# A change to a kernel

A Trainium2 kernel in Tile. Each change is traced through the code before it is run; then its result is given, and at the end why.

## The reference

~~~python
import numpy as np
import jax
import jax.numpy as jnp
def _softmax(x, axis=-1):
    return jax.nn.softmax(x, axis=axis)
def _gelu(x):
    return jax.nn.gelu(x, approximate=True)
def _silu(x):
    return jax.nn.silu(x)
def _sigmoid(x):
    return jax.nn.sigmoid(x)
def _layernorm(x, axis=-1, eps=1e-5):
    m = jnp.mean(x, axis=axis, keepdims=True)
    v = jnp.var(x, axis=axis, keepdims=True)
    return (x - m) / jnp.sqrt(v + eps)
def _scatter_add(tgt, idx, src, axis=0):
    return tgt.at[idx].add(src)
def _segment_sum(src, seg, n):
    return jax.ops.segment_sum(src, seg, n)
kernel_name = 'mk_adj_preln_d2_adj_256_83421f'
def setup_inputs(seed: int = 0):
    np.random.seed(seed)
    _w = jnp.asarray
    def _rec_inputs():
        import jax
        import jax.numpy as jnp
        _gk = jax.random.key(seed)
        x = -0.0005207 + 1.001 * jax.random.normal(jax.random.fold_in(_gk, 1), (8, 2048, 256), jnp.float32)
        _a = jax.random.bernoulli(jax.random.fold_in(_gk, 2), 0.015625, (2048, 2048))
        _a = jnp.logical_or(_a, jnp.swapaxes(_a, -1, -2))
        _a = jnp.logical_or(_a, jnp.eye(2048, dtype=bool))
        adj = _a.astype(jnp.int32)
        return x, adj
    x, adj = _rec_inputs()
    def _L0_gnn_setup():
        import jax, jax.numpy as jnp
        import numpy as np
        import math
        CHUNK = 256
        NUM_HEADS = 4
        EPS = 1e-05
        key = jax.random.key(seed)
        ks = jax.random.split(key, 12)
        B, N, F = (4, 2048, 256)
        x = jax.random.normal(ks[0], (B, N, F), dtype=jnp.float32)
        adj_matrix = jax.random.randint(ks[1], (N, N), 0, 2, dtype=jnp.int32)
        s = 1.0 / math.sqrt(F)
        Wq = jax.random.normal(ks[2], (F, F), dtype=jnp.float32) * s
        bq = jnp.zeros((F,), dtype=jnp.float32)
        Wk = jax.random.normal(ks[3], (F, F), dtype=jnp.float32) * s
        bk = jnp.zeros((F,), dtype=jnp.float32)
        Wv = jax.random.normal(ks[4], (F, F), dtype=jnp.float32) * s
        bv = jnp.zeros((F,), dtype=jnp.float32)
        Wo = jax.random.normal(ks[5], (F, F), dtype=jnp.float32) * s
        bo = jnp.zeros((F,), dtype=jnp.float32)
        gamma = jnp.ones((F,), dtype=jnp.float32)
        beta = jnp.zeros((F,), dtype=jnp.float32)
        return {'x': x, 'adj_matrix': adj_matrix, 'Wq': Wq, 'bq': bq, 'Wk': Wk, 'bk': bk, 'Wv': Wv, 'bv': bv, 'Wo': Wo, 'bo': bo, 'gamma': gamma, 'beta': beta}
    _L0_gnn_all = _L0_gnn_setup()
    _L0_gnn_in = {k: v for k, v in _L0_gnn_all.items() if k in ('Wq', 'bq', 'Wk', 'bk', 'Wv', 'bv', 'Wo', 'bo', 'gamma', 'beta', )}
    del _L0_gnn_all
    def _L1_gnn_setup():
        import jax, jax.numpy as jnp
        import numpy as np
        IN_DIM = 256
        OUT_DIM = 64
        NUM_HEADS = 4
        ALPHA = 0.2
        NEG_INF = -9000000000000000.0
        key = jax.random.key(seed)
        k1, k2, k3, k4 = jax.random.split(key, 4)
        B, N = (4, 2048)
        h = jax.random.normal(k1, (B, N, IN_DIM), dtype=jnp.float32)
        adj = jax.random.randint(k2, (N, N), 0, 2, dtype=jnp.int32)
        W = jax.random.normal(k3, (IN_DIM, NUM_HEADS * OUT_DIM), dtype=jnp.float32) * (1.0 / np.sqrt(IN_DIM))
        a = jax.random.normal(k4, (2 * OUT_DIM,), dtype=jnp.float32) * (1.0 / np.sqrt(2 * OUT_DIM))
        return {'h': h, 'adj': adj, 'W': W, 'a': a}
    _L1_gnn_all = _L1_gnn_setup()
    _L1_gnn_in = {k: v for k, v in _L1_gnn_all.items() if k in ('W', 'a', )}
    del _L1_gnn_all
    return {
        "x": x,
        "adj": adj,
        "L0_gnn_Wq": _L0_gnn_in["Wq"],
        "L0_gnn_bq": _L0_gnn_in["bq"],
        "L0_gnn_Wk": _L0_gnn_in["Wk"],
        "L0_gnn_bk": _L0_gnn_in["bk"],
        "L0_gnn_Wv": _L0_gnn_in["Wv"],
        "L0_gnn_bv": _L0_gnn_in["bv"],
        "L0_gnn_Wo": _L0_gnn_in["Wo"],
        "L0_gnn_bo": _L0_gnn_in["bo"],
        "L0_gnn_gamma": _L0_gnn_in["gamma"],
        "L0_gnn_beta": _L0_gnn_in["beta"],
        "L1_gnn_W": _L1_gnn_in["W"],
        "L1_gnn_a": _L1_gnn_in["a"],
    }
def reference(x, adj, L0_gnn_Wq, L0_gnn_bq, L0_gnn_Wk, L0_gnn_bk, L0_gnn_Wv, L0_gnn_bv, L0_gnn_Wo, L0_gnn_bo, L0_gnn_gamma, L0_gnn_beta, L1_gnn_W, L1_gnn_a):
    import jax
    import jax.numpy as jnp
    def _L0_gnn_ref(x, adj_matrix, Wq, bq, Wk, bk, Wv, bv, Wo, bo, gamma, beta):
        import jax, jax.numpy as jnp
        import numpy as np
        import math
        CHUNK = 256
        NUM_HEADS = 4
        EPS = 1e-05
        B, N, Fin = x.shape
        H = NUM_HEADS
        Dout = Wq.shape[0]
        Dh = Dout // H
        Nc = N // CHUNK
        q = (x @ Wq.T + bq).reshape(B, N, H, Dh).transpose(0, 2, 1, 3)
        k = (x @ Wk.T + bk).reshape(B, N, H, Dh).transpose(0, 2, 1, 3)
        v = (x @ Wv.T + bv).reshape(B, N, H, Dh).transpose(0, 2, 1, 3)
        kc = k.reshape(B, H, Nc, CHUNK, Dh)
        vc = v.reshape(B, H, Nc, CHUNK, Dh)
        scores = jnp.einsum('bhnd,bhjcd->bhnjc', q, kc) / jnp.sqrt(jnp.asarray(Dh, dtype=q.dtype))
        scores = jnp.clip(scores, -10.0, 10.0)
        mask = adj_matrix.reshape(N, Nc, CHUNK)[None, None]
        scores = jnp.where(mask == 0, jnp.asarray(-10.0, scores.dtype), scores)
        attn = jax.nn.softmax(scores, axis=-1)
        ctx = jnp.einsum('bhnjc,bhjcd->bhnd', attn, vc)
        ctx = ctx.transpose(0, 2, 1, 3).reshape(B, N, Dout)
        out = ctx @ Wo.T + bo
        out = out + x
        mu = jnp.mean(out, axis=-1, keepdims=True)
        var = jnp.mean(jnp.square(out - mu), axis=-1, keepdims=True)
        out = (out - mu) * jax.lax.rsqrt(var + EPS) * gamma + beta
        return out
    def _L1_gnn_ref(h, adj, W, a):
        import jax, jax.numpy as jnp
        import numpy as np
        IN_DIM = 256
        OUT_DIM = 64
        NUM_HEADS = 4
        ALPHA = 0.2
        NEG_INF = -9000000000000000.0
        B, N, _ = h.shape
        H, D = (NUM_HEADS, OUT_DIM)
        q = (h @ W).reshape(B, N, H, D)
        a_src, a_dst = (a[:D], a[D:])
        e_src = jnp.einsum('bnhd,d->bnh', q, a_src)
        e_dst = jnp.einsum('bnhd,d->bnh', q, a_dst)
        e = e_src[:, :, None, :] + e_dst[:, None, :, :]
        e = jnp.where(e >= 0, e, ALPHA * e)
        mask = (adj > 0)[None, :, :, None]
        e = jnp.where(mask, e, NEG_INF)
        attn = jax.nn.softmax(e, axis=2)
        h_prime = jnp.einsum('bijh,bjhd->bihd', attn, q)
        return jax.nn.elu(h_prime.reshape(B, N, H * D))
    h = jnp.maximum(_layernorm(x, axis=-1), 0.0)
    x = x + _L0_gnn_ref(h, adj, L0_gnn_Wq, L0_gnn_bq, L0_gnn_Wk, L0_gnn_bk, L0_gnn_Wv, L0_gnn_bv, L0_gnn_Wo, L0_gnn_bo, L0_gnn_gamma, L0_gnn_beta)
    h = jnp.maximum(_layernorm(x, axis=-1), 0.0)
    x = x + _L1_gnn_ref(h, adj, L1_gnn_W, L1_gnn_a)
    return x
_drawn_inputs = setup_inputs
def setup_inputs(seed=0):
    import zlib
    import numpy as np
    out = dict(_drawn_inputs(seed))
    spreads = {'L0_gnn_bq': (0.0, 0.8),
     'L0_gnn_bk': (0.0, 0.8),
     'L0_gnn_bv': (0.0, 0.1),
     'L0_gnn_bo': (0.0, 0.401),
     'L0_gnn_gamma': (1.0, 0.2),
     'L0_gnn_beta': (0.0, 0.1)}
    factors = {'L1_gnn_a': 4.396}
    for name, (base, spread) in spreads.items():
        noise = np.random.default_rng([zlib.crc32(name.encode()), seed]).standard_normal(out[name].shape)
        drawn = base * np.exp(spread * noise) if base else spread * noise
        out[name] = jnp.asarray(drawn.astype(out[name].dtype))
    for name, factor in factors.items():
        out[name] = (out[name] * factor).astype(out[name].dtype)
    return out
~~~

## The kernel

This version passes the check below. Parts that the changes do not touch are left out, as marked.

~~~python
from contextlib import ExitStack
import concourse.bass as bass
import concourse.tile as tile
from concourse import mybir
from concourse.masks import make_identity
from concourse._compat import with_exitstack
F32 = mybir.dt.float32
BF16 = mybir.dt.bfloat16
I32 = mybir.dt.int32
FP8 = mybir.dt.float8e5
AF = mybir.ActivationFunctionType
ALU = mybir.AluOpType
PSUM = bass.MemoryType.PSUM
P = 128
EPS = 1e-5
GONE = -float(2**53)
NEG_MAX = -3.0e38
EDGE = 80.0
FULL = 57344.0
SHIFT = 30.0
def bcast(ap, axis, n):
    ap = ap.unsqueeze(axis)
    shape = list(ap.shape)
    shape[axis] = n
    return ap.broadcast_to(shape)
def mean_rstd(nc, small, mv, n, tag):
    rstd = small.tile([P, n], F32, tag=tag, name=tag)
    nc.vector.tensor_scalar(rstd, mv[:, :, 1], EPS, None, ALU.add)
    nc.scalar.activation(rstd, rstd, AF.Sqrt)
    nc.vector.reciprocal(rstd, rstd)
    return rstd
def row_stats(nc, small, mv, row):
    st = small.tile([P, 6], F32, tag="st", name="st")
    nc.vector.bn_stats(st, row)
    nc.vector.bn_aggr(mv, st)
@with_exitstack
def gnn_layer(ctx, tc, x, adj, Wq, bq, Wk, bk, Wv, bv, Wo, bo, gamma, beta, x1, ident, dram):
    nc = tc.nc
    B, N, F = x.shape
    H = 4
    DH = F // H
    QB = 512
    NQB = N // QB
    NKT = N // P
    NCH = N // 256
    NT = QB // P
    FC = F // P
    const = ctx.enter_context(tc.tile_pool(name="g_const", bufs=1))
    rows = ctx.enter_context(tc.tile_pool(name="g_rows", bufs=6))
    work = ctx.enter_context(tc.tile_pool(name="g_work", bufs=2))
    small = ctx.enter_context(tc.tile_pool(name="g_small", bufs=4))
    ps_big = ctx.enter_context(tc.tile_pool(name="g_ps_big", bufs=2, space=PSUM))
    ps_one = ctx.enter_context(tc.tile_pool(name="g_ps_one", bufs=1, space=PSUM))
    def aux(dtype=F32):
        n = 512 if dtype == F32 else 1024
        return ps_one.tile([P, n], dtype, tag="aux", name="aux")
    ctx.enter_context(tc.manual_schedule())
    identb = const.tile([P, P], BF16, tag="identb", name="identb")
    nc.vector.tensor_copy(identb, ident)
    ones = const.tile([P, 32], F32, tag="ones", name="ones")
    nc.vector.memset(ones, 1.0)
    ones3 = const.tile([3, P], BF16, tag="ones3", name="ones3")
    nc.vector.memset(ones3, 1.0)
    def load_x(b, blk):
        xb = rows.tile([P, NT, F], F32, tag="x", name="x", bufs=3)
        nc.sync.dma_start(
            xb, x[b, blk * QB : (blk + 1) * QB, :].rearrange("(t p) f -> p t f", p=P)
        )
        return xb
    stats = {}
    def ahead(b):
        coming = load_x(b, 0)
        for blk in range(NQB):
            xb = coming
            if blk + 1 < NQB:
                coming = load_x(b, blk + 1)
            yield xb
    def statistics(b):
        mv = small.tile([P, NKT, 2], F32, tag="mv", name="mv", bufs=2)
        for blk, xb in enumerate(ahead(b)):
            if blk == 0:
                yield True
            for t in range(NT):
                row_stats(nc, small, mv[:, blk * NT + t, :], xb[:, t, :])
                if t % 2:
                    yield True
        rstd = small.tile([P, NKT], F32, tag="rstd", name="rstd", bufs=3)
        nc.vector.tensor_scalar(rstd, mv[:, :, 1], EPS, None, ALU.add)
        nc.scalar.activation(rstd, rstd, AF.Sqrt)
        yield True
        nc.vector.reciprocal(rstd, rstd)
        off = small.tile([P, NKT], F32, tag="off", name="off", bufs=3)
        nc.vector.scalar_tensor_tensor(off, mv[:, :, 0], -1.0, rstd, ALU.mult, ALU.mult)
        stats[b] = rstd, off
    wT = {}
    for name, w in (("q", Wq), ("k", Wk), ("v", Wv), ("o", Wo)):
        raw = work.tile([P, FC, F], F32, tag="o", name="w_raw")
        nc.sync.dma_start(raw, w.rearrange("(c p) f -> p c f", p=P))
        if name == "o":
            got = work.tile([P, FC, F], F32, tag="o", name="w_halves")
            for oc in range(FC):
                nc.vector.tensor_copy(
                    got[:, oc, :].rearrange("p (s h d) -> p h s d", s=2, h=H),
                    raw[:, oc, :].rearrange("p (h s d) -> p h s d", s=2, h=H),
                )
            raw = got
        ps = aux().rearrange("p (c f) -> p c f", c=2)
        for oc in range(FC):
# ... lines 109 to 112 left out
        wT[name] = const.tile([P, FC, F], F32, tag=f"w{name}", name=f"w{name}")
        nc.scalar.copy(wT[name], ps)
    bcol = {}
    for name, v in (("q", bq), ("k", bk)):
        bcol[name] = const.tile([P, FC], F32, tag=f"b{name}", name=f"b{name}")
        nc.sync.dma_start(bcol[name], v.rearrange("(c p) -> p c", p=P))
    brow = {}
    for name, v in (("v", bv), ("gamma", gamma), ("beta", beta)):
        brow[name] = const.tile([P, F], F32, tag=f"r{name}", name=f"r{name}")
        nc.sync.dma_start(brow[name], v.partition_broadcast(P))
    rest = work.tile([1, F], F32, tag="o", name="bo")
    nc.sync.dma_start(rest, bo.unsqueeze(0))
    bo_parts = work.tile([1, 3, F], BF16, tag="o", name="bo_parts")
# ... lines 126 to 129 left out
    bo3 = const.tile([3, F], BF16, tag="bo3", name="bo3")
    nc.sync.dma_start(bo3, bo_parts)
    limit = [
        const.tile([P, NKT, QB], FP8, tag=f"limit{qb}", name=f"limit{qb}") for qb in range(NQB)
    ]
    made = []
    def make_limit(qb):
        def load(t, half):
            q0 = qb * QB + t * P
            a = rows.tile([P, 1024], I32, tag="E", name="adj_in", bufs=8)
            nc.sync.dma_start(a, adj[q0 : q0 + P, half * 1024 : (half + 1) * 1024])
            return a
        parts = [(t, half) for t in range(NT) for half in range(2)]
        coming = load(*parts[0])
        yield True
        for k, (t, half) in enumerate(parts):
            a = coming
            if k + 1 < len(parts):
                coming = load(*parts[k + 1])
            m = work.tile([P, 1024], BF16, tag="o", name="mask_in")
            nc.vector.tensor_scalar(m, a, 0.0, 2.0 * EDGE, ALU.not_equal, ALU.mult)
            ps = aux(BF16).rearrange("p (k q) -> p k q", q=P)
            for j in range(8):
                nc.tensor.transpose(ps[:, j, :], m[:, j * P : (j + 1) * P], identb)
            nc.scalar.activation(
                limit[qb][:, half * 8 : (half + 1) * 8, t * P : (t + 1) * P],
                ps, AF.Copy, bias=-EDGE, saturate=False,
            )
            if k + 1 == len(parts):
                made.append(qb)
            yield
    def project(b, qs, ks, vs):
        rstd, off = stats[b]
        def normal(blk, xb, two):
            hs = []
            for t in (2 * two, 2 * two + 1):
                n = blk * NT + t
                h = work.tile([P, F], F32, tag="h", name="h", bufs=4)
                nc.scalar.activation(
                    h, xb[:, t, :], AF.Relu, scale=rstd[:, n : n + 1], bias=off[:, n : n + 1]
                )
                hs.append(h)
            return hs
        for blk, xb in enumerate(ahead(b)):
            while b and here[0] < (b - 1) * NQB * NCH + (NCH, 2 * NCH, 3 * NCH + 2, 4 * NCH - 1)[blk]:
                yield False
            if blk == 0:
                yield True
            hs = normal(blk, xb, 0)
            yield True
            hT = work.tile([P, FC, QB], F32, tag="hT", name="hT", bufs=1)
            for two in range(NT // 2):
                ps = aux().rearrange("p (t c r) -> p c t r", t=2, c=FC)
                for u in range(2):
# ... lines 184 to 187 left out
                nc.scalar.copy(
                    hT[:, :, two * 256 : (two + 1) * 256].rearrange("p c (t r) -> p c t r", t=2), ps
                )
                if two == 0:
                    hs = normal(blk, xb, 1)
                yield
            for name, to in (("q", qs), ("k", ks)):
                r = rows.tile(
                    [P, FC, QB], F32, tag=name, name=f"{name}T", bufs=4 if name == "q" else 6
                )
                for oc in range(FC):
# ... lines 199 to 207 left out
                    nc.scalar.activation(
                        r[:, oc, :], ps, AF.Identity, bias=bcol[name][:, oc : oc + 1]
                    )
                    if oc == FC - 1:
                        to.append(r)
                    yield
            r = rows.tile([P, NT, F], F32, tag="v", name="v")
            for two in range(NT // 2):
                ps = aux().rearrange("p (t f) -> p t f", t=2)
                for u in range(2):
                    t = 2 * two + u
                    for ic in range(FC):
                        nc.tensor.matmul(
# ... lines 221 to 226 left out
                nc.vector.tensor_tensor(
                    r[:, 2 * two : 2 * two + 2, :], ps, bcast(brow["v"], 1, 2), ALU.add
                )
                if two == 1:
                    vs.append(r)
                yield
    def scores(qb, kt, hp, qs, ks):
        ps = ps_big.tile([P, 2, QB], F32, tag="big", name="big")
        for hh in range(2):
            own = slice(hh * DH, (hh + 1) * DH)
            nc.tensor.matmul(
                ps[:, hh, :],
                ks[kt // NT][own, hp, (kt % NT) * P : (kt % NT + 1) * P],
                qs[qb][own, hp, :],
                start=True,
                stop=True,
            )
        e = rows.tile([P, 2, QB], F32, tag="E", name="E", bufs=8)
        nc.vector.scalar_tensor_tensor(
            e, ps, -EDGE, bcast(limit[qb][:, kt, :], 1, 2), ALU.max, ALU.min
        )
        nc.scalar.activation(e, e, AF.Exp, scale=0.125)
        return e
    def weigh(kt, es, vs, both, first):
        for part in range(2):
            for h in range(H):
                mine = slice(h * DH + 32 * part, h * DH + 32 * part + 32)
                nc.tensor.matmul(
                    both[32 * h : 32 * h + 32, part, :],
                    vs[kt // NT][:, kt % NT, mine],
                    es[h // 2][:, h % 2, :],
                    start=first,
                    stop=not first,
                )
    def add_up(es, sums):
        for h in range(H):
            nc.tensor.matmul(
                sums[32 * h : 32 * h + 32, :], ones, es[h // 2][:, h % 2, :], start=True, stop=True
            )
    def evacuate(both, sums):
        c = work.tile([P, 2, QB], F32, tag="c", name="c", bufs=3)
        nc.scalar.copy(c, both)
        s = work.tile([P, QB], F32, tag="s", name="s", bufs=1)
        nc.scalar.copy(s, sums)
        got = small.tile([P, 16], F32, tag="sum", name="sum")
        nc.sync.dma_start(got, s[0:P:32, :].rearrange("h (j i) -> h j i", i=16))
        return c, got
    def invert(got):
        nc.vector.reciprocal(got, got)
        held = dram.tile([H, QB], F32, tag="inv", name="inv", bufs=3)
        nc.sync.dma_start(held.rearrange("h (j i) -> (h j) i", i=16), got)
        return held
    def spread(held):
        r = work.tile([P, QB], F32, tag="r", name="r")
        for h in range(H):
            nc.sync.dma_start(r[32 * h : 32 * h + 32, :], held[h, :].partition_broadcast(32))
        return r
    def accumulate(acc, c, r, first):
        nc.vector.tensor_tensor(acc if first else c, c, bcast(r, 1, 2), ALU.mult)
        if not first:
            nc.gpsimd.tensor_tensor(acc, acc, c, ALU.add)
    def finish(b, qb, acc):
        rstd, off = stats[b]
        xb = load_x(b, qb)
        yield True
        o = work.tile([P, NT, F], F32, tag="o", name="o")
        mv2 = small.tile([P, NT, 2], F32, tag="mv2", name="mv2", bufs=2)
        def residual(two):
            for t in (2 * two, 2 * two + 1):
                n = qb * NT + t
                nc.scalar.activation(
                    o[:, t, :], xb[:, t, :], AF.Relu, scale=rstd[:, n : n + 1], bias=off[:, n : n + 1]
                )
        residual(0)
        yield True
        for two in range(NT // 2):
            ps = aux().rearrange("p (t f) -> p t f", t=2)
            for u in range(2):
                t = 2 * two + u
                for part in range(2):
                    nc.tensor.matmul(
                        ps[:, u, :],
                        acc[:, part, t * P : (t + 1) * P],
                        wT["o"][:, part, :],
                        start=(part == 0),
                        stop=False,
                    )
                nc.tensor.matmul(ps[:, u, :], ones3, bo3, start=False, stop=True)
            mine = o[:, 2 * two : 2 * two + 2, :]
            nc.vector.tensor_tensor(mine, mine, ps, ALU.add)
            if two == 0:
                residual(1)
            yield
            for u in range(2):
                t = 2 * two + u
                row_stats(nc, small, mv2[:, t, :], o[:, t, :])
            if two == 0:
                yield True
        rstd2 = small.tile([P, NT], F32, tag="rstd2", name="rstd2")
        nc.vector.tensor_scalar(rstd2, mv2[:, :, 1], EPS, None, ALU.add)
        nc.scalar.activation(rstd2, rstd2, AF.Sqrt)
        yield True
        nc.vector.reciprocal(rstd2, rstd2)
        for t in range(NT):
            nc.vector.tensor_scalar(
                o[:, t, :], o[:, t, :], mv2[:, t, 0:1], rstd2[:, t : t + 1],
                ALU.subtract, ALU.mult,
            )
        nc.gpsimd.tensor_tensor(o, o, bcast(brow["gamma"], 1, NT), ALU.mult)
        nc.gpsimd.tensor_tensor(o, o, bcast(brow["beta"], 1, NT), ALU.add)
        nc.gpsimd.tensor_tensor(o, o, xb, ALU.add)
        nc.gpsimd.dma_start(
            x1[b][qb * QB : (qb + 1) * QB, :].rearrange("(t p) f -> p t f", p=P), o
        )
        yield True
    aside = []
    here = [0]
    def advance(light=True):
        for steps_of in list(aside):
            got = next(steps_of, aside)
            if got is None or got and not light:
                return True
            if got is True:
                return advance(False) or True
            if got is aside:
                aside.remove(steps_of)
        return False
    def drain(until=lambda: False):
        while not until() and advance():
            pass
    qkv = {}
    def batch(b):
        yield from statistics(b)
        qkv[b] = ([], [], [])
        yield from project(b, *qkv[b])
    steps = [(b, qb, c) for b in range(B) for qb in range(NQB) for c in range(NCH)]
    aside.append(make_limit(0))
    drain()
    aside.append(batch(0))
    accs = {}
    def prepared(step):
        b, qb, c = step
        drain(lambda: qb in made and b in qkv and len(qkv[b][1]) > c // 2)
        qs, ks, _ = qkv[b]
        tiles = []
        for kt in (2 * c, 2 * c + 1):
            tiles.append([scores(qb, kt, hp, qs, ks) for hp in range(2)])
            if len(tiles) < 2:
                yield tiles[0]
        for hp in range(2):
            both = work.tile([P, 2, QB], F32, tag=f"add{hp}", name=f"add{hp}", bufs=1)
            nc.gpsimd.tensor_tensor(both, tiles[0][hp], tiles[1][hp], ALU.add)
            tiles.append(both)
        yield tiles[1]
        yield tiles[2:]
    ready = list(prepared(steps[0]))
    evacuated, inverted, spread_out = [], None, []
    for n in range(len(steps) + 2):
        coming = prepared(steps[n + 1]) if n + 1 < len(steps) else iter(())
        following = []
        here[0] = n
        if n < len(steps):
            b, qb, c = steps[n]
            if b == 0 and c == 0 and qb + 1 < NQB:
                aside.append(make_limit(qb + 1))
            if (qb, c) == (0, 2) and b + 1 < B:
                aside.append(batch(b + 1))
            drain(lambda: len(qkv[b][2]) > c // 2)
            both = ps_one.tile([P, 2, QB], F32, tag="both", name="both")
            sums = ps_one.tile([P, QB], F32, tag="sums", name="sums")
        for k in range(2):
            following += [e for e in (next(coming, None),) if e]
            if n < len(steps):
                weigh(2 * c + k, ready[k], qkv[b][2], both, k == 0)
                if k == 1:
                    add_up(ready[2], sums)
            if k == 1:
                taken = spread_out.pop() if spread_out else None
                if evacuated:
                    step, chunk, got = evacuated.pop()
                    inverted = step, chunk, invert(got)
                if taken:
                    (b0, qb0, c0), chunk, r = taken
                    if c0 == 0:
                        accs[qb0] = work.tile([P, 2, QB], F32, tag="acc", name="acc")
                    accumulate(accs[qb0], chunk, r, c0 == 0)
                    if c0 == NCH - 1:
                        aside.insert(0, finish(b0, qb0, accs[qb0]))
                if n < len(steps):
                    evacuated.append((steps[n], *evacuate(both, sums)))
                if inverted:
                    spread_out.append((*inverted[:2], spread(inverted[2])))
                    inverted = None
            advance()
        ready = following + list(coming)
    drain()
@with_exitstack
def gat_fast(ctx, tc, x1, adj, W, a, out, ident, dram, verdict):
    nc = tc.nc
    B, N, F = out.shape
    H = 4
    D = F // H
    BLK = 512
    NB = N // BLK
    NT = BLK // P
    NI = N // P
    FC = F // P
    const = ctx.enter_context(tc.tile_pool(name="f_const", bufs=1))
    rows = ctx.enter_context(tc.tile_pool(name="f_rows", bufs=6))
    work = ctx.enter_context(tc.tile_pool(name="f_work", bufs=2))
    small = ctx.enter_context(tc.tile_pool(name="f_small", bufs=2))
    ps_ctx = ctx.enter_context(tc.tile_pool(name="f_ps_ctx", bufs=1, space=PSUM))
    ps_pj = ctx.enter_context(tc.tile_pool(name="f_ps_pj", bufs=1, space=PSUM))
    def pj(dtype=F32):
        return ps_pj.tile([P, 1024 if dtype == F32 else 2048], dtype, tag="pj", name="pj")
    identb = const.tile([P, P], BF16, tag="identb", name="identb")
    nc.vector.tensor_copy(identb, ident)
    ones = const.tile([P, 32], F32, tag="ones", name="ones")
    nc.vector.memset(ones, 1.0)
    worst = const.tile([P, 2], F32, tag="worst", name="worst")
    nc.vector.memset(worst, 0.0)
    mask = const.tile([P, NI, N], FP8, tag="mask", name="mask")
    for i in range(NI):
        raw = rows.tile([P, N], I32, tag="e", name="adj_in")
        nc.sync.dma_start(raw, adj[i * P : (i + 1) * P, :])
        m = work.tile([P, N], BF16, tag="z", name="mask_in", bufs=1)
        nc.vector.tensor_scalar(m, raw, 0.0, None, ALU.is_gt)
        ps = pj(BF16).rearrange("p (k q) -> p k q", q=P)
        for k in range(NI):
            nc.tensor.transpose(ps[:, k, :], m[:, k * P : (k + 1) * P], identb)
        nc.scalar.activation(mask[:, :, i * P : (i + 1) * P], ps, AF.Copy, scale=FULL, saturate=False)
    w_sb = const.tile([P, FC, F], F32, tag="w", name="w")
    nc.sync.dma_start(w_sb, W.rearrange("(c p) f -> p c f", p=P))
    a_sb = const.tile([P, 2, D], F32, tag="a", name="a")
    nc.sync.dma_start(a_sb, a.rearrange("(s d) -> s d", s=2).partition_broadcast(P))
    wa = const.tile([P, FC, 64], F32, tag="wa", name="wa")
    nc.vector.memset(wa, 0.0)
    for ic in range(FC):
        for s in range(2):
            prod = small.tile([P, H, D], F32, tag="prod", name="prod")
            nc.vector.tensor_tensor(
                prod, w_sb[:, ic, :].rearrange("p (h d) -> p h d", h=H), bcast(a_sb[:, s, :], 1, H), ALU.mult
            )
            nc.vector.tensor_reduce(
                wa[:, ic, 32 * s : 32 * s + H], prod, mybir.AxisListType.X, ALU.add
            )
    def load_x(b):
        xs = []
        for blk in range(NB):
            xb = rows.tile([P, NT, F], F32, tag="x", name="x", bufs=4)
            nc.sync.dma_start(
                xb, x1[b][blk * BLK : (blk + 1) * BLK, :].rearrange("(t p) f -> p t f", p=P)
            )
            xs.append(xb)
        return xs
    def stats(xs):
        mv = small.tile([P, NI, 2], F32, tag="mv", name="mv")
        for n in range(NI):
            row_stats(nc, small, mv[:, n, :], xs[n // NT][:, n % NT, :])
        return mv, mean_rstd(nc, small, mv, NI, "rstd")
    def turn(blk, xs, mv, rstd):
        ps = pj().rearrange("p (c f) -> p c f", c=2)
        for t in range(NT):
            n = blk * NT + t
            h = work.tile([P, F], F32, tag="h", name="h")
            nc.vector.tensor_scalar(
                h, xs[blk][:, t, :], mv[:, n, 0:1], rstd[:, n : n + 1], ALU.subtract, ALU.mult
            )
            for c in range(FC):
# ... lines 496 to 498 left out
        hT = work.tile([P, FC, BLK], F32, tag="hT", name="hT", bufs=1)
        nc.scalar.activation(hT, ps, AF.Relu)
        return hT
    def queries(hT):
# ... lines 503 to 512 left out
        qn = rows.tile([P, NT, F], F32, tag="qn", name="qn", bufs=8)
        nc.scalar.copy(qn, ps)
        return qn
    def terms(blk, hT, er):
        ps = pj()[:64, :BLK]
        for ic in range(FC):
            nc.tensor.matmul(
                ps, wa[:, ic, :], hT[:, ic, :], start=(ic == 0), stop=(ic == FC - 1)
            )
        nc.vector.tensor_copy(er[:, blk * BLK : (blk + 1) * BLK], ps)
    def spread(b, er):
        nc.vector.tensor_reduce(er[:, N : N + 1], er[:, :N], mybir.AxisListType.X, ALU.max)
        nc.vector.tensor_reduce(er[:, N + 1 : N + 2], er[:, :N], mybir.AxisListType.X, ALU.min)
        held = dram.tile([2 * H, N + 2], F32, tag=f"er{b}", name=f"er{b}")
        nc.sync.dma_start(held[:H, :], er[:H, :])
        nc.sync.dma_start(held[H:, :], er[32 : 32 + H, :])
        gm = small.tile([P, 2 * H, 2], F32, tag="gm", name="gm")
# ... lines 530 to 533 left out
        off = small.tile([P, H], F32, tag="off", name="off")
        nc.vector.tensor_scalar(off, gm[:, H:, 0], -0.2, -SHIFT, ALU.mult, ALU.add)
        up = small.tile([P, 2, H], F32, tag="up", name="up")
        nc.vector.tensor_tensor(up[:, 0, :], gm[:, :H, 0], gm[:, H:, 0], ALU.add)
        nc.vector.tensor_tensor(up[:, 1, :], gm[:, H:, 0], gm[:, H:, 1], ALU.subtract)
        nc.vector.tensor_scalar(up[:, 1, :], up[:, 1, :], 0.25, None, ALU.mult)
        most = small.tile([P, 1], F32, tag="most", name="most")
        nc.vector.tensor_reduce(most, up, mybir.AxisListType.XY, ALU.max)
        nc.vector.tensor_tensor(worst[:, 0:1], worst[:, 0:1], most, ALU.max)
        up_col = small.tile([P, NI, H], F32, tag="up_col", name="up_col")
        low_col = small.tile([P, NI, H], F32, tag="low_col", name="low_col")
        nc.vector.tensor_tensor(up_col, ps[:, :, 32 : 32 + H], bcast(off, 1, NI), ALU.add)
        nc.vector.scalar_tensor_tensor(
            low_col, ps[:, :, 32 : 32 + H], 0.2, bcast(off, 1, NI), ALU.mult, ALU.add
        )
        nc.scalar.activation(low_col, low_col, AF.Exp)
        return held, up_col, low_col
    def sources(held, hp):
        es = []
        for hh in range(2):
            e = rows.tile([P, N], F32, tag="es", name="es", bufs=4)
            nc.sync.dma_start(e, held[2 * hp + hh, :N].partition_broadcast(P))
            es.append(e)
        return es
    def weights(jt, hp, es, up_col, low_col):
        got = []
        for hh in range(2):
            h = 2 * hp + hh
            e = rows.tile([P, N], F32, tag="e", name="e")
            nc.scalar.activation(e, es[hh], AF.Exp, scale=0.8, bias=up_col[:, jt, h : h + 1])
            nc.vector.scalar_tensor_tensor(
                e, e, low_col[:, jt, h : h + 1], mask[:, jt, :], ALU.max, ALU.min
            )
            got.append(e)
        return got
    def weigh(jt, hp, es, qn, acc, den):
        first, last = jt == 0, jt == NI - 1
# ... lines 571 to 589 left out
    def evacuate(acc, den):
        cT = work.tile([P, NB, BLK], F32, tag="cT", name="cT", bufs=1)
        dT = work.tile([P, 2, BLK], F32, tag="dT", name="dT", bufs=1)
        for blk in range(NB):
            nc.scalar.copy(cT[:, blk, :], acc[:, blk, :])
        for s in range(2):
            nc.vector.tensor_copy(dT[:, s, :], den[:, s, :])
        return cT, dT
    def inverse(dT):
# ... lines 599 to 604 left out
        r = small.tile([P, NI, 2], F32, tag="r", name="r")
# ... lines 606 to 611 left out
        most = small.tile([P, 1], F32, tag="most", name="most_r")
# ... lines 613 to 615 left out
    def half(to, blk, hp):
        mine = to[blk * BLK : (blk + 1) * BLK, hp * P : (hp + 1) * P]
        return mine.rearrange("(t p) f -> p t f", p=P)
    def finish(b, hp, two, cT, r):
        ps = pj().rearrange("p (n f) -> p n f", f=P)
        for n in range(8):
            nc.tensor.transpose(
                ps[:, n, :], cT[:, 2 * two + n // NT, (n % NT) * P : (n % NT + 1) * P], ident
            )
        xh = []
        for k in range(2):
            xh.append(work.tile([P, NT, P], F32, tag="xh", name="xh"))
            nc.sync.dma_start(xh[k], half(x1[b], 2 * two + k, hp))
        z = work.tile([P, 8, P], F32, tag="z", name="z", bufs=1)
        nc.vector.tensor_tensor(
            z.rearrange("p n (h d) -> p (n h) d", h=2),
            ps.rearrange("p n (h d) -> p (n h) d", h=2),
            bcast(r[:, 8 * two : 8 * two + 8, :].rearrange("p n h -> p (n h)"), 2, D),
            ALU.mult,
        )
        low = work.tile([P, 8, P], F32, tag="low", name="low", bufs=1)
        nc.scalar.activation(low, z, AF.Relu, scale=-1.0)
        nc.scalar.activation(low, low, AF.Exp, scale=-1.0)
        nc.vector.scalar_tensor_tensor(z, z, 0.0, low, ALU.max, ALU.add)
        for k in range(2):
            nc.vector.scalar_tensor_tensor(
                xh[k], z[:, k * NT : (k + 1) * NT, :], -1.0, xh[k], ALU.add, ALU.add
            )
            nc.sync.dma_start(half(out[b], 2 * two + k, hp), xh[k])
    def preparation(b, got):
        xs = load_x(b)
        mv, rstd = stats(xs)
        er = work.tile([64, N + 2], F32, tag="er", name="er", bufs=1)
        qn = []
        for blk in range(NB):
            hT = turn(blk, xs, mv, rstd)
            yield
            qn.append(queries(hT))
            yield
            terms(blk, hT, er)
            yield
        held, up_col, low_col = spread(b, er)
        got.append((qn, held, up_col, low_col))
        yield
    def ending(b, hp, acc, den):
        cT, dT = evacuate(acc, den)
        yield
        r = inverse(dT)
        yield
        for two in range(2):
            finish(b, hp, two, cT, r)
            yield
    got = []
    for _ in preparation(0, got):
        pass
    qn, held, up_col, low_col = got.pop()
    es = {0: sources(held, 0)}
    ready = weights(0, 0, es[0], up_col, low_col)
    end = iter(())
    for b in range(B):
        prepare = iter(())
        for hp in range(2):
            acc = ps_ctx.tile([P, NB, BLK], F32, tag="acc", name="acc")
            den = ps_ctx.tile([P, 2, BLK], F32, tag="den", name="den")
            for jt in range(NI):
                now = ready
                if hp == 0 and jt == 4:
                    es[1] = sources(held, 1)
                if hp == 0 and jt == 5 and b + 1 < B:
                    prepare = preparation(b + 1, got)
                if jt + 1 < NI:
                    ready = weights(jt + 1, hp, es[hp], up_col, low_col)
                elif hp == 0:
                    ready = weights(0, 1, es[1], up_col, low_col)
                else:
                    for _ in prepare:
                        pass
                    if got:
                        after = got.pop()
                        es = {0: sources(after[1], 0)}
                        ready = weights(0, 0, es[0], after[2], after[3])
                if next(end, end) is end:
                    next(prepare, None)
                weigh(jt, hp, now, qn, acc, den)
            for _ in end:
# ... lines 701 to 707 left out
    bad = small.tile([P, 2], F32, tag="bad", name="bad")
    nc.vector.tensor_scalar(bad[:, 0:1], worst[:, 0:1], 50.0, None, ALU.is_gt)
    nc.vector.tensor_scalar(bad[:, 1:2], worst[:, 1:2], 1e35, None, ALU.is_gt)
    ps = pj()
    nc.tensor.matmul(ps[:1, :2], ones[:, 0:1], bad, start=True, stop=True)
    total = small.tile([1, 1], F32, tag="total", name="total")
    nc.vector.tensor_reduce(total, ps[:1, :2], mybir.AxisListType.X, ALU.add)
    nc.vector.tensor_scalar(verdict, total, 0.0, None, ALU.is_gt)
@with_exitstack
def gat_layer(ctx, tc, x1, adj, W, a, out, ident):
    nc = tc.nc
    B, N, F = out.shape
    H = 4
    D = F // H
    BLK = 512
    NB = N // BLK
    NT = BLK // P
    NI = N // P
    FC = F // P
    const = ctx.enter_context(tc.tile_pool(name="a_const", bufs=1))
    rows = ctx.enter_context(tc.tile_pool(name="a_rows", bufs=5))
    wide = ctx.enter_context(tc.tile_pool(name="a_wide", bufs=3))
    work = ctx.enter_context(tc.tile_pool(name="a_work", bufs=2))
    small = ctx.enter_context(tc.tile_pool(name="a_small", bufs=4))
    ps_big = ctx.enter_context(tc.tile_pool(name="a_ps_big", bufs=2, space=PSUM))
    ps_pj = ctx.enter_context(tc.tile_pool(name="a_ps_pj", bufs=1, space=PSUM))
    ps_o = ctx.enter_context(tc.tile_pool(name="a_ps_o", bufs=2, space=PSUM))
    def load_x(b, blk):
        xb = rows.tile([P, NT, F], F32, tag="x", name="x")
        nc.sync.dma_start(
            xb, x1[b][blk * BLK : (blk + 1) * BLK, :].rearrange("(t p) f -> p t f", p=P)
        )
        return xb
    first = [load_x(0, blk) for blk in range(NB)]
    w_sb = const.tile([P, FC, F], F32, tag="w", name="w")
    nc.sync.dma_start(w_sb, W.rearrange("(c p) f -> p c f", p=P))
    a_src = const.tile([P, 2], F32, tag="a_src", name="a_src")
    nc.vector.memset(a_src, 0.0)
    a_col = const.tile([P, 1], F32, tag="a_col", name="a_col")
# ... lines 747 to 750 left out
    a_dst = const.tile([P, P], F32, tag="a_dst", name="a_dst")
    nc.vector.tensor_copy(a_dst, a_col.broadcast_to([P, P]))
    mask = []
    for i in range(NI):
        raw = wide.tile([P, N], I32, tag="wide", name="adj_in")
        nc.sync.dma_start(raw, adj[i * P : (i + 1) * P, :])
        m = const.tile([P, N], BF16, tag=f"mask{i}", name=f"mask{i}")
        nc.vector.tensor_scalar(m, raw, 0.0, GONE, ALU.is_le, ALU.mult)
        mask.append(m)
    def pj():
        return ps_pj.tile([P, 1024], F32, tag="pj", name="pj")
    def project(xb):
        mv = small.tile([P, NT, 2], F32, tag="mv", name="mv", bufs=2)
        for t in range(NT):
            row_stats(nc, small, mv[:, t, :], xb[:, t, :])
        rstd = mean_rstd(nc, small, mv, NT, "rstd")
        ps = pj().rearrange("p (c f) -> p c f", c=2)
        for t in range(NT):
            h = work.tile([P, F], F32, tag="h", name="h")
            nc.vector.tensor_scalar(h, xb[:, t, :], mv[:, t, 0:1], 0.0, ALU.subtract, ALU.max)
            nc.scalar.activation(h, h, AF.Copy, scale=rstd[:, t : t + 1])
            for c in range(FC):
                nc.tensor.transpose(
                    ps[:, c, t * P : (t + 1) * P], h[:, c * P : (c + 1) * P], ident
                )
        hT = work.tile([P, FC, BLK], F32, tag="hT", name="hT", bufs=1)
# ... lines 777 to 787 left out
        qn = rows.tile([P, NT, F], F32, tag="qn", name="qn", bufs=7)
# ... lines 789 to 799 left out
        qT = rows.tile([P, FC, BLK], F32, tag="qT", name="qT", bufs=4)
        nc.scalar.copy(qT, ps)
        ps = pj()[:, : NT * H].rearrange("p (t h) -> p t h", h=H)
        for t in range(NT):
            for oc in range(FC):
                nc.tensor.matmul(
                    ps[:, t, 2 * oc : 2 * oc + 2],
                    qT[:, oc, t * P : (t + 1) * P],
                    a_src,
                    start=True,
                    stop=True,
                )
        es = small.tile([P, NT, H], F32, tag="es", name="es", bufs=8)
        nc.vector.tensor_scalar(es, ps, 0.8, None, ALU.mult)
        return xb, qn, qT, es
    def destinations(h, blocks):
        own = slice((h % 2) * D, (h % 2 + 1) * D)
        ed = work.tile([P, N], F32, tag="ed", name="ed")
        ed02 = work.tile([P, N], F32, tag="ed02", name="ed02")
        for two in range(NB // 2):
            ps = pj()
            for k in range(2):
                nc.tensor.matmul(
                    ps[:, k * BLK : (k + 1) * BLK],
                    a_dst[own, :],
                    blocks[2 * two + k][2][own, h // 2, :],
                    start=True,
                    stop=True,
                )
            cols = slice(two * 1024, (two + 1) * 1024)
            nc.vector.tensor_copy(ed[:, cols], ps)
            nc.scalar.activation(ed02[:, cols], ps, AF.Copy, scale=0.2)
        return ed, ed02
    def attend(h, i, ed, ed02, blocks):
        es = blocks[i // NT][3]
        e = wide.tile([P, N], F32, tag="wide", name="e")
        nc.vector.scalar_tensor_tensor(
            e, ed, es[:, i % NT, h : h + 1], ed02, ALU.add, ALU.max
        )
        top = small.tile([P, 1], F32, tag="top", name="top")
        nc.vector.tensor_tensor_reduce(
            e, e, mask[i], 1.0, NEG_MAX, ALU.add, ALU.max, top
        )
        nc.vector.tensor_scalar(top, top, -1.0, None, ALU.mult)
        return e, top
    def exponentials(e, top):
        den = small.tile([P, 1], F32, tag="den", name="den")
        nc.scalar.activation(e, e, AF.Exp, bias=top, accum_out=den)
        return den
    def turn(e):
        eT = []
        for half in range(2):
            ps = ps_big.tile([P, 8, P], F32, tag="eT", name="eT_ps")
            for k in range(8):
                j = half * 8 + k
                nc.tensor.transpose(ps[:, k, :], e[:, j * P : (j + 1) * P], ident)
            t = wide.tile([P, 8, P], F32, tag="eT", name="eT")
            nc.scalar.copy(t, ps)
            eT.append(t)
        return eT
    def weigh(h, eT, blocks):
        ps = ps_o.tile([P, D], F32, tag="o", name="o_ps")
        for j in range(NI):
            nc.tensor.matmul(
                ps,
                eT[j // 8][:, j % 8, :],
                blocks[j // NT][1][:, j % NT, h * D : (h + 1) * D],
                start=(j == 0),
                stop=(j == NI - 1),
            )
        return ps
    def finish(b, h, i, ps, den, blocks):
        r = small.tile([P, 1], F32, tag="r", name="r")
        nc.vector.reciprocal(r, den)
        lo = small.tile([P, D], F32, tag="lo", name="lo", bufs=2)
        hi = small.tile([P, D], F32, tag="hi", name="hi", bufs=2)
        nc.vector.tensor_scalar(lo, ps, r, 0.0, ALU.mult, ALU.min)
        nc.vector.tensor_scalar(hi, ps, r, 0.0, ALU.mult, ALU.max)
        nc.scalar.activation(lo, lo, AF.Exp)
        nc.gpsimd.tensor_scalar(lo, lo, -1.0, None, ALU.add)
        nc.gpsimd.tensor_tensor(hi, hi, lo, ALU.add)
        xb = blocks[i // NT][0]
        mine = xb[:, i % NT, h * D : (h + 1) * D]
        nc.gpsimd.tensor_tensor(mine, mine, hi, ALU.add)
        if h == H - 1 and i % NT == NT - 1:
            blk = i // NT
            nc.gpsimd.dma_start(
                out[b, blk * BLK : (blk + 1) * BLK, :].rearrange("(t p) f -> p t f", p=P), xb
            )
    blocks = [project(xb) for xb in first]
    steps = [(h, i) for h in range(H) for i in range(NI)]
# ... lines 891 to 921 left out
):
    nc = tc.nc
    B, N, F = x.shape
    const = ctx.enter_context(tc.tile_pool(name="const", bufs=1))
    dram = ctx.enter_context(tc.tile_pool(name="dram", bufs=1, space=bass.MemoryType.DRAM))
    ident = const.tile([P, P], F32, tag="ident", name="ident")
    make_identity(nc, ident)
    x1 = [dram.tile([N, F], F32, tag=f"x1_{b}", name=f"x1_{b}") for b in range(B)]
    gnn_layer(tc, x, adj, Wq, bq, Wk, bk, Wv, bv, Wo, bo, gamma, beta, x1, ident, dram)
    verdict = const.tile([1, 1], I32, tag="verdict", name="verdict")
# ... lines 932 to 934 left out
_INS = [
# ... lines 936 to 938 left out
_OUTS = [((8, 2048, 256), "float32")]
def kernel(**inputs):
# ... lines 941 to 947 left out
    for name in _INS:
        v = _np.ascontiguousarray(inputs[name])
        arrays[f"in_{name}_dram"] = v
        args.append(
            nc.dram_tensor(
# ... lines 953 to 955 left out
    for i, (shape, dtype) in enumerate(_OUTS):
        dt = _mybir.dt.from_np(_np.dtype(dtype))
        args.append(nc.dram_tensor(f"out_{i}_dram", shape, dt, kind="ExternalOutput").ap())
# ... lines 959 to 961 left out
    got = tuple(r.results[0][f"out_{i}_dram"] for i in range(len(_OUTS)))
    return got[0]
~~~

## The check

Each version is built for the chip and then run in the instruction-level simulator with its race detector on. The run must end, and the outputs must be finite and agree with the reference within bounds. A version can fail by a data race, a semaphore race, a deadlock, NaN or inf, wrong values, a read of memory that it has not written, or a refusal by the build. The simulator fills memory that was never written with NaN and refuses most reads of bytes that still belong to an earlier tile. Tile gives a tile its slot at its first write; tiles of one tag take their slots in the order in which the code first writes them, while other ready work may be reordered; a deadlock over slots is found when the kernel is built.

## Change 1, to the kernel above

~~~diff
--- before.py
+++ after.py
@@ -61,6 +61,8 @@
     nc.vector.memset(ones, 1.0)
     ones3 = const.tile([3, P], BF16, tag="ones3", name="ones3")
     nc.vector.memset(ones3, 1.0)
+    eps = const.tile([P, 1], F32, tag="eps", name="eps")
+    nc.vector.memset(eps, EPS)
     def load_x(b, blk):
         xb = rows.tile([P, NT, F], F32, tag="x", name="x", bufs=3)
         nc.sync.dma_start(
@@ -80,18 +82,21 @@
         for blk, xb in enumerate(ahead(b)):
             if blk == 0:
                 yield True
+                yield True
             for t in range(NT):
                 row_stats(nc, small, mv[:, blk * NT + t, :], xb[:, t, :])
                 if t % 2:
                     yield True
         rstd = small.tile([P, NKT], F32, tag="rstd", name="rstd", bufs=3)
-        nc.vector.tensor_scalar(rstd, mv[:, :, 1], EPS, None, ALU.add)
-        nc.scalar.activation(rstd, rstd, AF.Sqrt)
+        off = small.tile([P, NKT], F32, tag="off", name="off", bufs=3)
+        nc.scalar.activation(rstd, mv[:, :, 1], AF.Sqrt, bias=eps)
+        nc.scalar.activation(off, mv[:, :, 0], AF.Copy, scale=-1.0)
         yield True
         nc.vector.reciprocal(rstd, rstd)
-        off = small.tile([P, NKT], F32, tag="off", name="off", bufs=3)
-        nc.vector.scalar_tensor_tensor(off, mv[:, :, 0], -1.0, rstd, ALU.mult, ALU.mult)
+        nc.gpsimd.tensor_tensor(off, off, rstd, ALU.mult)
         stats[b] = rstd, off
+        yield True
+        yield True
     wT = {}
     for name, w in (("q", Wq), ("k", Wk), ("v", Wv), ("o", Wo)):
         raw = work.tile([P, FC, F], F32, tag="o", name="w_raw")
@@ -141,7 +146,7 @@
             return a
         parts = [(t, half) for t in range(NT) for half in range(2)]
         coming = load(*parts[0])
-        yield True
+        yield
         for k, (t, half) in enumerate(parts):
             a = coming
             if k + 1 < len(parts):
@@ -174,6 +179,7 @@
             while b and here[0] < (b - 1) * NQB * NCH + (NCH, 2 * NCH, 3 * NCH + 2, 4 * NCH - 1)[blk]:
                 yield False
             if blk == 0:
+                yield True
                 yield True
             hs = normal(blk, xb, 0)
             yield True
@@ -288,7 +294,9 @@
     def finish(b, qb, acc):
         rstd, off = stats[b]
         xb = load_x(b, qb)
-        yield True
+        n = here[0]
+        while here[0] < n + 1:
+            yield False
         o = work.tile([P, NT, F], F32, tag="o", name="o")
         mv2 = small.tile([P, NT, 2], F32, tag="mv2", name="mv2", bufs=2)
         def residual(two):
@@ -298,7 +306,8 @@
                     o[:, t, :], xb[:, t, :], AF.Relu, scale=rstd[:, n : n + 1], bias=off[:, n : n + 1]
                 )
         residual(0)
-        yield True
+        while here[0] < n + 2:
+            yield False
         for two in range(NT // 2):
             ps = aux().rearrange("p (t f) -> p t f", t=2)
             for u in range(2):
@@ -320,20 +329,19 @@
             for u in range(2):
                 t = 2 * two + u
                 row_stats(nc, small, mv2[:, t, :], o[:, t, :])
-            if two == 0:
-                yield True
         rstd2 = small.tile([P, NT], F32, tag="rstd2", name="rstd2")
-        nc.vector.tensor_scalar(rstd2, mv2[:, :, 1], EPS, None, ALU.add)
-        nc.scalar.activation(rstd2, rstd2, AF.Sqrt)
+        nc.scalar.activation(rstd2, mv2[:, :, 1], AF.Sqrt, bias=eps)
         yield True
         nc.vector.reciprocal(rstd2, rstd2)
         for t in range(NT):
-            nc.vector.tensor_scalar(
+            nc.gpsimd.tensor_scalar(
                 o[:, t, :], o[:, t, :], mv2[:, t, 0:1], rstd2[:, t : t + 1],
                 ALU.subtract, ALU.mult,
             )
         nc.gpsimd.tensor_tensor(o, o, bcast(brow["gamma"], 1, NT), ALU.mult)
+        yield True
         nc.gpsimd.tensor_tensor(o, o, bcast(brow["beta"], 1, NT), ALU.add)
+        yield True
         nc.gpsimd.tensor_tensor(o, o, xb, ALU.add)
         nc.gpsimd.dma_start(
             x1[b][qb * QB : (qb + 1) * QB, :].rearrange("(t p) f -> p t f", p=P), o
@@ -341,16 +349,16 @@
         yield True
     aside = []
     here = [0]
-    def advance(light=True):
+    def advance():
+        moved = False
         for steps_of in list(aside):
             got = next(steps_of, aside)
-            if got is None or got and not light:
-                return True
-            if got is True:
-                return advance(False) or True
             if got is aside:
                 aside.remove(steps_of)
-        return False
+            moved = moved or got is not False
+            if got is None:
+                break
+        return moved
     def drain(until=lambda: False):
         while not until() and advance():
             pass
@@ -419,6 +427,7 @@
                     inverted = None
             advance()
         ready = following + list(coming)
+    here[0] = len(steps) + NCH
     drain()
 @with_exitstack
 def gat_fast(ctx, tc, x1, adj, W, a, out, ident, dram, verdict):
~~~

### Trace

1. The hunks, in order.
 - `eps`: a new const tile [P,1] F32 with a memset.
 - `statistics`: one more early yield; `off` is written by ScalarE, then multiplied on GpSimd; Sqrt takes `bias=eps`; two trailing yields.
 - `make_limit`: first yield changes from True to None.
 - `project`: one more `yield True` at block 0.
 - `finish`: two waits on `here[0]`, one yield removed, two added; Sqrt with bias; normalisation moved to GpSimd. Tags x, o, mv2, rstd2, acc and aux are involved.
 - `advance`: a True no longer stops the pass; only None breaks.
 - End: `here[0] = len(steps) + NCH` before the last `drain()`.

2. Space. Bytes per partition in this layer:
 - const 45248: identb 256, ones 128, ones3 256, weights 8192, two bias columns 64, three rows 3072, bo3 512, limits 32768.
 - rows 110592: x 12288, E 32768, q 16384, k 24576, v 24576.
 - work 51200: o 8192, h 4096, hT 4096, add0/add1 8192, c 12288, s 2048, r 4096, acc 8192.
 - small about 1216; the outer ident and verdict 544.
 The sum is about 208800. The Trainium skill's SBUF page gives 224 − 16, about 208 KiB usable. `eps`, padded to 32 bytes, fits.

3. Operands. `nc.scalar.activation(rstd, mv[:, :, 1], AF.Sqrt, bias=eps)` reads [P,16] with a step of two elements and a [P,1] F32 bias in SBUF. The Trainium skill's ScalarE page describes func(scale·in + bias) with a [128,1] pointer bias, so sqrt(var + EPS) is unchanged. `eps` is memset before any generator runs. `AF.Copy, scale=-1.0` gives −mean in `off`; GpSimd then forms −mean·rstd, the old value. All new GpSimd operands (`o`, `mv2`, `rstd2`, `off`, `rstd`) are SBUF, so the ban on PSUM is not touched. Tile tracks the hand-overs between ScalarE, VectorE and GpSimd on these tiles, and between GpSimd instructions.

4. Names in `finish`. `n = here[0]` sits beside `n = qb * NT + t`. Could `residual` overwrite the wait's base? That assignment is inside the nested `def residual`, hence local to it. The base stays.

5. Can `drain` stop too soon? `advance` returns False only if every generator yields False; a finished generator counts as movement. `finish` yielding False does not hide progress of others. The needed generators are gated by project's unchanged conditions: block 0 of batch b opens at (b−1)·32+8 and is needed by `prepared` at b·32−1; block 3 opens at b·32−1 and is needed at b·32+5. All open in time, so `prepared` finds the blocks it needs in `qkv[b]`.

6. The tail. With 256 steps, n reaches 257. The last chunk is evacuated at 255, inverted and spread at 256, taken at 257; finish(7,3) is inserted, loads x, records 257 and yields False. Without the new assignment `drain` would stop there. `here[0] = 264` satisfies 258 and 259, so the last x1 block is written.

7. Tag x, three slots. `ahead` holds two tiles (current and coming), `finish` one. Can two batches overlap now that True lets later generators move? First case: batch(1) is appended at n=2 behind batch(0) and make_limit(1).
 - n=0: block 1 yields True, limit yield 1.
 - n=2: block 2 True, limit 2. n=4: block 3 True, limit 3.
 - n=6: batch(0) ends, limits 4 and 5. n=7: `drain` takes limits 6 to 9; then make_limit ends and batch(1) loads its first x tiles.
 Every earlier pass broke at a None from batch(0) or make_limit(1). The bare `yield` at the end of make_limit's loop matters here. By n=7 project(0) holds no x.

8. Steady case, with steps relative to the start of batch b−1. Project(b) block 2 opens at 26: True, then None. At 27 finish(b−1,2), inserted at 25, consumes both passes with None. Blocks continue over 28, 29, 30 and 31's first pass; block 3's first `normal` is at 31's second pass, its second at 32's first pass. Its x tile has no later reader. batch(b+1) is appended at 34 and is kept behind batch(b)'s Nones (34, then 36), starting at 37. finish(b−1,3), inserted at 33, still holds one x until 37's second pass; statistics(b+1) holds two. Total three.

9. Does b=1 reach that cadence? Statistics(1) has 13 True yields, from n=7 to n=14 with finish(0,0) blocking n=11. Block 0 projects over 15–20, with n=19 lost to finish(0,1). Block 1 starts at 21. At n=23 the drain for limit 3 pushes block 1 to its end, then project yields False at gate 26 and make_limit(3) completes. From 26 the cadence is that of step 8. Two batches never hold x together.

10. Long-lived slots. `finish` now keeps its x and its `o` while other generators allocate from the same tags. With x the live count is at most 3. With tag o (two slots), one `o` plus one `mask_in` at a time makes two: each mask is read by its transposes before the yield. Would a strict rotation strand a held slot? Tile takes slots from a free pool, so any released slot serves; the live counts decide. Two finishes do not overlap: one lasts about 4.5 steps and they start 8 apart.

11. Other tags. E: during `prepared` at most 6 e tiles are live, plus two adj_in from one make_limit, 8 of 8; `qb in made` forces each limit before the next is appended. acc: finish reads its acc at n0+2 while the next is first written at n0+1, two of two; the third comes at n0+9. aux has one slot, and each use is evacuated before its yield. rstd/off have three slots: batch b−1's last reads come at relative 35, batch b+1's writes near 42. q, k and v follow project's unchanged gates.

12. Left-out parts of `project`, `scores` and `weigh` are not touched by the diff. Riskiest new access: the x loads while `finish` holds its tile across steps. It closes on `if got is None: break` with make_limit's bare `yield`, and on project's block-3 tile being finished before batch(b+1) starts. No fault was found; the remaining doubt is slot handling in the builder and GpSimd `tensor_scalar` with two pointer scalars, on which the Trainium skill does not say anything restrictive. The forecast is a pass.

Verdict before the run: it passes the check (chance of passing: 85 in 100).

### Result

The version passed the check. It also gave the right result on a Trainium2 chip.

## Why change 1 passed

A near version produced NaN or inf:

~~~text
NonfiniteError: x1_7_72 has 131072 nan elements, 100%
~~~

From that version to this one:

~~~diff
--- before.py
+++ after.py
@@ -428,4 +428,5 @@
             advance()
         ready = following + list(coming)
+    here[0] = len(steps) + NCH
     drain()
 @with_exitstack
~~~

The pass depends on one line, `here[0] = len(steps) + NCH`. `finish` now parks on `while here[0] < n + 1` and `while here[0] < n + 2`, and only the main loop moves `here[0]`.

With 256 steps that loop ends at 257. The last chunk is evacuated at 255, spread at 256 and taken at 257, so `finish(7, 3)` is inserted there and records n = 257. Its waits need 258 and 259. The added line sets 264, so the closing `drain()` runs it through its `nc.gpsimd.dma_start` into `x1[7]`.

The near version lacks only that line. There the generator yields False, `moved` stays False, `drain` stops, and the last 512 rows of `x1[7]` are never stored. The message counts 131072 NaN elements, which is 512 × 256, one whole block. The reader is likely `load_x` in `gat_fast`, since `half` reads only 512 × 128; the message does not name the instruction.

The deciding rule is in the code: `moved = moved or got is not False`. The setup's NaN fill makes the missing store visible.

The trace in hindsight. One slip was found, on which the forecast does not hang: step 12 speaks of left-out parts of `scores` and `weigh`, but in `gnn_layer` both are printed whole, and of the three only `project` has lines left out. Step 6 decided the case: it saw that "Without the new assignment `drain` would stop there", and the near run confirms it. Its values recount: 257 recorded, 258 and 259 needed, 264 given. Step 2's sum, 208800 bytes of about 208 KiB, and the slot counts of steps 7 to 11 also recount from the code. The result settles step 12's open doubts for this kernel, slot handling in the builder and GpSimd `tensor_scalar` with two pointer scalars, both in the simulator and in the reported chip run. Two counts rest in part on left-out lines: step 2's sum assumes that they allocate no further tile, and step 11's aux count takes the q and k `ps` of `project` from them. Step 12 set those of `project` aside as untouched by the diff.

To carry over. When a generator is made to wait on a loop counter and its drain stops once nothing moves, check that the counter is pushed past the last waiter's threshold after the loop, before the final drain.
